# A change to a kernel

A Trainium2 kernel in raw Bass. Each change is traced through the code before it is run; then its result is given, and at the end why.

## The inputs

From the reference program:

~~~python
kernel_name = 'mk_hybrid_d1_jaxref_r8_20dd0f'
~~~

The reference program's inputs, by name, type and shape:

~~~text
L0_attn_a_x: float32 [16, 256, 128]
L0_attn_a_Wq: float32 [128, 128]
L0_attn_a_bq: float32 [128]
L0_attn_a_Wk: float32 [128, 128]
L0_attn_a_bk: float32 [128]
L0_attn_a_Wv: float32 [128, 128]
L0_attn_a_bv: float32 [128]
L0_attn_a_Wo: float32 [128, 128]
L0_attn_a_bo: float32 [128]
L0_attn_b_c_attn_w: float32 [128, 384]
L0_attn_b_c_attn_b: float32 [384]
L0_attn_b_c_proj_w: float32 [128, 128]
L0_attn_b_c_proj_b: float32 [128]
L0_ffn_gate_w: float32 [64, 128]
L0_ffn_gate_bias: float32 [64]
L0_ffn_Wg: float32 [64, 88, 128]
L0_ffn_Wu: float32 [64, 88, 128]
L0_ffn_Wd: float32 [64, 128, 88]
L0_ffn_Sg: float32 [176, 128]
L0_ffn_Su: float32 [176, 128]
L0_ffn_Sd: float32 [128, 176]
~~~

## The kernel

This version passes the check below. Parts that the changes do not touch are left out, as marked.

~~~python
from contextlib import ExitStack
import numpy as np
import concourse.bass as bass
from concourse import mybir
F32 = mybir.dt.float32
F32R = mybir.dt.float32r
F16 = mybir.dt.float16
BF16 = mybir.dt.bfloat16
I32 = mybir.dt.int32
ACT = mybir.ActivationFunctionType
ALU = mybir.AluOpType
AX = mybir.AxisListType
P = 128
D = 128
# ... lines 15 to 19 left out
HEADS, HD = 16, 8
QUADS = HEADS // 4
EXPERTS, INNER = 64, 88
# ... lines 23 to 28 left out
NEG = -1.0e30
SCALE = 1.0 / float(np.sqrt(HD))
NSUBS = TOKENS // P
PAIRS = NSUBS // 2
U32 = mybir.dt.uint32
RUN = 4
TAIL = 2 * P
HALF = P // 2
SLOTS = 5
LOCAL = 304
LOCAL_PAD = 320
TILE_RUNS = 32
MTILES = 368
MGROUPS = MTILES // 4
DUMP = MTILES * TILE_RUNS
RUN_ROWS = DUMP + PAIRS * P
XS, WS, HS, TS = 64.0, 16.0, 16.0, 64.0
GUW = 4 * INNER
YS = 16.0
# ... lines 48 to 64 stand in the diff
                                channel_multiplier=-1))
        then(pool.memset(quadrant(g.same_half, h, h), 1.0))
        for k in range(2):
            t = quadrant(g.same_expert, h, k)
# ... lines 69 to 110 stand in the diff
                if n < NTILES:
                    if n >= C:
                        pe.wait_ge(squared, n - C + 1)
                        pe.wait_ge(normed, n - C + 1)
                    pe.matmul(centre[n % C], g.centre[:], g.x_res[:, n * TILE:(n + 1) * TILE], start=True,
                              stop=True).then_inc(centred, 1)
# ... lines 117 to 122 left out
                if logits and n >= 4:
                    m = n - 4
                    pe.wait_ge(hi_ready, m + 1)
                    pe.wait_ge(lo_ready, m + 1)
                    for s in range(NSUB):
                        k = m * NSUB + s
                        out = g.bank[4 + k // 8][:, (k % 8) * EXPERTS:(k % 8 + 1) * EXPERTS]
                        at = slice(k * P, (k + 1) * P)
                        pe.matmul(out, g.xh[:, at], g.gate16[:, 0, :], start=True, stop=False)
# ... lines 132 to 137 stand in the diff
            for n in range(NTILES + 2):
                if n < NTILES:
                    act.wait_ge(centred, n + 1)
                    if n >= 2:
                        act.wait_ge(var_ready, n - 1)
                    act.activation(sq[:, n % 2, :], centre[n % C], ACT.Square).then_inc(squared, 1)
                if 1 <= n <= NTILES:
                    m = n - 1
                    act.wait_ge(var_ready, m + 1)
                    if m >= 2:
                        act.wait_ge(rstd_ready, m - 1)
                    act.activation(log[:, m % 2, :], var[m % V], ACT.Ln, bias=g.ln_eps[:, 0:1]).then_inc(log_ready, 1)
                    act.wait_ge(log_ready, m + 1)
# ... lines 151 to 156 stand in the diff
                if n < NTILES:
                    dve.wait_ge(rstd_ready, n + 1)
                    dve.wait_ge(centred, n + 1)
                    if n >= 3:
                        dve.wait_ge(hi_ready, n - 2)
                        dve.wait_ge(lo_ready, n - 2)
                    dve.tensor_tensor(xn[:, n % 3, :], centre[n % C], rstd[:, n % 2, :], ALU.mult).then_inc(normed, 1)
                if n >= 1:
                    m = n - 1
                    at = slice(m * TILE, (m + 1) * TILE)
# ... lines 167 to 179 stand in the diff
        sem = g.sems(tag)
        N = NSUBS * EXPERTS
        scores = g.scores
        choice = sb("choice", [P, N])
        work = sb("work", [P, N])
        work2 = sb("work2", [P, N])
# ... lines 186 to 195 left out
        (runs, before, ends, start4, both, upto, base, delta, block64) = (
            sb(n, [P, PAIRS]) for n in ("runs", "before", "ends", "start4", "both", "upto", "base", "delta", "block64"))
# ... lines 198 to 203 left out
        (scored, chain, turned, copied, picked_ready, ranked, counted, runs_ready, nth_ready, nthT_ready, placed,
         tiles_ready, tile0_ready, halves_ready, wT_ready, wT_copied, owner_ready, parts_ready, passed_ready,
         passed_sum, found_ready, placed_by_half) = (
             sem(n) for n in ("scored", "chain", "turned", "copied", "picked_ready", "ranked", "counted", "runs_ready",
# ... lines 208 to 217 left out
        block = ctx.enter_context(nc.Block())
        @block.scalar
        def _(act):
            for k in range(4):
                i = act.activation(scores[:, k * 512:(k + 1) * 512], g.bank[4 + k], ACT.Sigmoid, scale=1.0 / (XS * WS))
                i.then_inc(scored, 1)
            for k in range(8):
                act.wait_ge(turned, k + 1)
                act.activation(g.xw[:, 4 * k:4 * k + 4, :].rearrange("p b c -> p (b c)"), g.bank[k % 4].bitcast(F16),
                               ACT.Copy).then_inc(copied, 1)
            for h, dst in enumerate((g.w_hi, g.w_lo)):
                for u in range(2):
                    act.wait_ge(wT_ready, 2 * h + u + 1)
                    act.activation(dst[:, 8 * u:8 * u + 8, :].rearrange("p q t -> p (q t)"),
                                   g.bank[(6 + u, u)[h]].bitcast(F16), ACT.Copy).then_inc(wT_copied, 1)
        @block.vector
        def _(dve):
            steps = [0]
            def link(ins):
                steps[0] += 1
                ins.then_inc(chain, 1)
                dve.wait_ge(chain, steps[0])
# ... lines 240 to 284 left out
            dve.tensor_scalar(picked[:], work[:], NEG / 2, None, ALU.is_lt).then_inc(picked_ready, 1)
# ... lines 286 to 294 left out
            dve.tensor_scalar(runs[:], runs[:], ROUND, None, ALU.subtract).then_inc(runs_ready, 1)
# ... lines 296 to 310 left out
            dve.tensor_scalar(tiles[:], tiles[:], ROUND, None, ALU.subtract).then_inc(tiles_ready, 1)
            link(dve.tensor_tensor(base[:], upto[:], both[:], ALU.subtract))
            link(dve.tensor_tensor(base[:], ps_first, base[:], ALU.add))
            dve.tensor_tensor(base[:], base[:], before[:], ALU.subtract).then_inc(placed, 1)
            link(dve.tensor_tensor(w3, w3, total[:].unsqueeze(2).to_broadcast([P, NSUBS, EXPERTS]), ALU.mult))
            hi, lo = (halves[:, h, :, :].rearrange("p q m -> p (q m)") for h in range(2))
            link(dve.tensor_copy(hi, work[:]))
            dve.tensor_tensor(lo, work[:], hi, ALU.subtract).then_inc(halves_ready, 1)
# ... lines 319 to 323 left out
            dve.tensor_scalar(passed[:], g.ramp[0:EXPERTS, :], tile1[0:EXPERTS, 0:1], None, ALU.is_ge).then_inc(passed_ready, 1)
# ... lines 325 to 359 left out
        def _(pe):
# ... lines 361 to 391 left out
            pe.matmul(ps_tile0, g.earlier[:], tiles[:], start=True, stop=True).then_inc(tile0_ready, 1)
# ... lines 393 to 401 left out
            pe.matmul(ps_passed, g.ones16[0:EXPERTS, 0:1], passed[:], start=True, stop=True).then_inc(passed_sum, 1)
# ... lines 403 to 413 left out
def dispatch(nc, g, tag):
    with ExitStack() as ctx:
        def sb(n, s, d=F32): return ctx.enter_context(nc.sbuf_tensor(f"{tag}_{n}", s, d))
        sem = g.sems(tag)
# ... lines 418 to 423 left out
        (offsets_ready, pick_ready, rows_ready, sent_act, sent_dve, gate_up, silu_done, h_ready, hh_ready, hl_ready,
         down_done, added, nth4_ready) = (sem(n) for n in (
             "offsets_ready", "pick_ready", "rows_ready", "sent_act", "sent_dve", "gate_up", "silu_done", "h_ready",
             "hh_ready", "hl_ready", "down_done", "added", "nth4_ready"))
        padded = sem("padded")
        written = [sem(f"written{k}") for k in range(6)]
# ... lines 430 to 441 left out
        block = ctx.enter_context(nc.Block())
# ... lines 443 to 572 left out
        def _(pool):
            for k in range(K):
                q, c = divmod(k, SLOTS)
                wait_sent(pool, k)
                pool.indirect_dma_start(
                    out=g.x_table, out_offset=bass.IndirectOffsetOnAxis(ap=g.row[:, q, c:c + 1].bitcast(U32), axis=0),
                    in_=sent[:, k % 6, :], in_offset=None).then_inc(written[k % 6], 16)
            for k in range(6):
                pool.wait_ge(written[k], 16 * ((K - k + 5) // 6))
def experts(nc, g, tag):
    with ExitStack() as ctx:
        def sb(n, s, d=F32): return ctx.enter_context(nc.sbuf_tensor(f"{tag}_{n}", s, d))
        sem = g.sems(tag)
# ... lines 586 to 596 left out
        loaded = [sem(f"loaded{k}") for k in range(4)]
        stored = [sem(f"stored{k}") for k in range(4)]
        G = MGROUPS
        block = ctx.enter_context(nc.Block())
        @block.sync
        def _(sp):
            def load(s):
                sp.dma_start(xg[s % 4][:], g.x_table[s * P:(s + 1) * P, :]).then_inc(loaded[s % 4], 16)
            def store(s):
                sp.wait_ge(y_ready, s + 1)
                rows = g.y_table[s * P:(s + 1) * P, :].rearrange("(i r) (j d) -> j r i d", r=TILE_RUNS, d=2 * D)
                for j in range(RUN):
                    sp.dma_start(rows[j], y[s % 4][j * TILE_RUNS:(j + 1) * TILE_RUNS, :, :, :].rearrange("r i h d -> r i (h d)")).then_inc(stored[s % 4], 16)
            for s in range(4):
                load(s)
            for s in range(G):
                if s + 4 < G:
                    sp.wait_ge(turned, s + 1)
                    load(s + 4)
                if s >= 4:
                    store(s - 4)
            for s in range(G - 4, G):
                store(s)
            for k in range(4):
                sp.wait_ge(stored[k], 16 * RUN * (G // 4))
        @block.tensor
        def _(pe):
            at = [None] * G
            def part(tensor, start, n):
# ... lines 626 to 694 left out
        def _(act):
            for s in range(G + 2):
                if s < G:
                    act.wait_ge(turned, s + 1)
                    if s >= 3:
                        act.wait_ge(up_done, s - 2)
                    act.activation(xT[s % 3][:].rearrange("p h j r -> p (h j r)"), ps_T[s % 2].bitcast(F16),
                                   ACT.Copy).then_inc(xT_ready, 1)
                if 1 <= s <= G:
                    m = s - 1
                    act.wait_ge(gate_done, m + 1)
                    if m >= 3:
                        act.wait_ge(hl_ready, m - 2)
                    act.activation(h[m % 3][:], ps_gate[m % 2][0:INNER, :], ACT.Silu, scale=1.0 / (XS * WS)).then_inc(silu_done, 1)
                if s >= 2:
                    m = s - 2
                    act.wait_ge(h_ready, m + 1)
                    if m >= 3:
                        act.wait_ge(down_done, m - 2)
                    act.activation(hh[m % 3][:], h[m % 3][:], ACT.Copy).then_inc(hh_ready, 1)
        @block.vector
        def _(dve):
            for s in range(G + 4):
                if 1 <= s <= G:
                    m = s - 1
                    dve.wait_ge(up_done, m + 1)
                    dve.wait_ge(silu_done, m + 1)
                    dve.scalar_tensor_tensor(h[m % 3][:], ps_up[m % 2][0:INNER, :], HS / (XS * WS), h[m % 3][:], ALU.mult,
                                             ALU.mult).then_inc(h_ready, 1)
                if s >= 4:
                    m = s - 4
                    dve.wait_ge(down_done, m + 1)
                    if m >= 4:
                        dve.wait_ge(stored[m % 4], 16 * RUN * (m // 4))
                    out = ps_out[m % 2].rearrange("p (i d) -> p i d", d=D)
                    dve.tensor_scalar(y[m % 4][:, :, 0, :], out, YS / (WS * HS), None, ALU.mult).then_inc(yh_ready, 1)
                    dve.wait_ge(yh_ready, m + 1)
                    dve.scalar_tensor_tensor(y[m % 4][:, :, 1, :], out, YS / (WS * HS), y[m % 4][:, :, 0, :], ALU.mult,
                                             ALU.subtract).then_inc(y_ready, 1)
        @block.gpsimd
        def _(pool):
            for m in range(G):
                pool.wait_ge(hh_ready, m + 1)
                pool.wait_ge(h_ready, m + 1)
                if m >= 3:
                    pool.wait_ge(down_done, m - 2)
                pool.tensor_tensor(hl[m % 3][:], h[m % 3][:], hh[m % 3][:], ALU.subtract).then_inc(hl_ready, 1)
def combine(nc, g, tag, out_dram):
    with ExitStack() as ctx:
        def sb(n, s, d=F32): return ctx.enter_context(nc.sbuf_tensor(f"{tag}_{n}", s, d))
        sem = g.sems(tag)
# ... lines 746 to 757 left out
        block = ctx.enter_context(nc.Block())
        @block.gpsimd
        def _(pool):
            def fetch(out, q, slot):
                return pool.indirect_dma_start(
                    out=out.rearrange("p j h d -> p (j h d)"), out_offset=None, in_=g.y_table,
                    in_offset=bass.IndirectOffsetOnAxis(ap=g.row[:, q, slot:slot + 1].bitcast(U32), axis=0))
            for q in range(PAIRS):
                if q >= 2:
                    pool.wait_ge(tail_summed, q - 1)
                fetch(tails[:, q % 2], q, 4).then_inc(tail_read[q % 2], 16)
                for b in (2 * q, 2 * q + 1):
                    if b >= 3:
                        pool.wait_ge(summed, b - 2)
                    for c in range(2):
                        fetch(rows[:, b % 3, c], q, 2 * (b % 2) + c).then_inc(read[2 * (b % 3) + c], 16)
# ... lines 774 to 828 left out
        def _(act):
            def copy_block(b):
                act.wait_ge(block_made, b + 1)
                if b >= 2:
                    act.wait_ge(block_back, b - 1)
                act.activation(weight[:, b % 2, :, :], ps_block[b % 2].rearrange("p (k t) -> p k t", k=3)[:, 1:3, :],
                               ACT.Copy).then_inc(block_copied, 1)
            for q in range(PAIRS):
                act.wait_ge(tail_made, q + 1)
                if q >= 1:
                    act.wait_ge(tail_back, q)
                act.activation(weight_t[:], ps_tail[:, P:3 * P].rearrange("p (k t) -> p k t", k=2), ACT.Copy).then_inc(tail_copied, 1)
                copy_block(2 * q)
                copy_block(2 * q + 1)
# ... lines 843 to 868 left out
            def _(sp):
                for n in range(NTILES):
                    at = slice(n * TILE, (n + 1) * TILE)
                    sp.wait_ge(added, NSUB * (n + 1))
                    sp.dma_start(out_dram[:, at], g.x_res[:, at]).then_inc(stored, 16)
                sp.wait_ge(stored, 16 * NTILES)
def flow_attention(nc, g, ins, tag):
    with ExitStack() as ctx:
        def sb(n, s, d=F32): return ctx.enter_context(nc.sbuf_tensor(f"{tag}_{n}", s, d))
        sem = g.sems(tag)
        w16 = sb("w16", [P, 2, 3 * D], F16)
# ... lines 880 to 921 left out
        block = ctx.enter_context(nc.Block())
# ... lines 923 to 928 left out
        def _(sp):
# ... lines 930 to 935 left out
            for i in range(N):
# ... lines 937 to 940 left out
                sp.dma_start(d_stage[:], ins["wd"][i * COLS:(i + 1) * COLS, :].rearrange("(e p) d -> p e d", p=INNER)).then_inc(w_loaded, 16)
                if i == 0:
                    sp.wait_ge(cleared, 1)
                for k in range(ZERO_PER):
                    rows = slice((i * ZERO_PER + k) * P, (i * ZERO_PER + k + 1) * P)
                    sp.dma_start(g.x_table[rows, :], zero[:]).then_inc(zeroed, 16)
            for k in range(PAIRS):
                rows = slice(DUMP + k * P, DUMP + (k + 1) * P)
                sp.dma_start(g.y_table[rows, :], zero[:]).then_inc(zeroed, 16)
            sp.wait_ge(zeroed, 16 * (ZERO_PER * N + PAIRS))
# ... lines 951 to 1022 left out
        def _(act):
# ... lines 1024 to 1026 left out
            act.activation(w16[:, 0, :], g.wqkv_a[:], ACT.Copy, scale=WS).then_inc(hi_made, 1)
            def take(i):
# ... lines 1029 to 1031 left out
                act.activation(qk[:, i % 2, :, :].rearrange("p s d -> p (s d)"), ps_qk, ACT.Sigmoid, scale=1.0 / (XS * WS)).then_inc(qk_ready, 1)
                act.activation(v[:, i % 2, :, :].rearrange("p s d -> p (s d)"), ps_v, ACT.Copy, scale=1.0 / (XS * WS)).then_inc(v_copied, 1)
# ... lines 1034 to 1042 left out
            act.activation(sd_stage[:], sd_stage[:], ACT.Copy, scale=WS).then_inc(s_scaled, 1)
# ... lines 1044 to 1046 left out
            act.activation(g.sd[:, :, 0:D], sd_stage[:], ACT.Copy).then_inc(s_hi, 1)
            for i in range(N + 2):
                done = i - 2
                if done >= 0:
# ... lines 1051 to 1053 left out
                    act.activation(oT[:], ps_oT, ACT.Copy).then_inc(oT_copied, 1)
                if i < N:
# ... lines 1056 to 1068 left out
                    act.activation(d_stage[:], d_stage[:], ACT.Copy, scale=WS).then_inc(w_scaled, 1)
# ... lines 1070 to 1072 left out
                    act.activation(g.wd[0][:, i * PER:(i + 1) * PER, :], d_stage[:], ACT.Copy).then_inc(w_hi, 1)
        @block.vector
        def _(dve):
            steps = [0]
            def link(ins):
                steps[0] += 1
                ins.then_inc(chain, 1)
                dve.wait_ge(chain, steps[0])
# ... lines 1081 to 1084 left out
            def heads(ap):
                return ap.rearrange("p s (h d) -> p s h d", d=HD)
            def mix(j, s):
# ... lines 1088 to 1096 left out
                dve.tensor_tensor(dots[1][:].rearrange("p (h m d) -> p h m d", m=HD, d=HD),
                                  ps_kv[s % 2].rearrange("p (h m d) -> p h m d", m=HD, d=HD), q4, ALU.mult).then_inc(mixed, 1)
# ... lines 1099 to 1101 left out
            dve.scalar_tensor_tensor(w16[:, 1, :], g.wqkv_a[:], WS, w16[:, 0, :], ALU.mult, ALU.subtract).then_inc(w16_ready, 1)
            dve.tensor_tensor(bias16[32:33, :], bias[32:33, :], bias_hi[32:33, :], ALU.subtract).then_inc(w16_ready, 1)
# ... lines 1104 to 1157 left out
        def _(pool):
            pool.memset(bias[:], 0.0).then_inc(unit_ready, 1)
            pool.memset(unit[:], XS * WS).then_inc(unit_ready, 1)
            pool.memset(eps[:], FLOW_EPS).then_inc(unit_ready, 1)
            pool.memset(zero[:], 0.0).then_inc(cleared, 1)
            def heads(ap):
# ... lines 1164 to 1166 left out
            for i in range(N):
# ... lines 1168 to 1170 left out
                pool.tensor_tensor(heads(vi), heads(vi), over_head(comp[:]), ALU.mult).then_inc(vs_ready, 1)
                pool.wait_ge(vs_ready, i + 1)
                for s in range(4):
                    n = 4 * i + s
                    if s == 2:
# ... lines 1176 to 1178 left out
                        pool.tensor_tensor(heads(qs[:, i % 2, :, :]), heads(qk[:, i % 2, :, 0:D]), over_head(alloc[:]), ALU.mult).then_inc(qs_ready, 1)
# ... lines 1180 to 1182 left out
                    v4 = v[:, i % 2, s, :].rearrange("p (h m) -> p h m", m=HD).unsqueeze(3).to_broadcast([P, HEADS, HD, HD])
                    k4 = qk[:, i % 2, s, D:2 * D].rearrange("p (h d) -> p h d", d=HD).unsqueeze(2).to_broadcast([P, HEADS, HD, HD])
                    pool.tensor_tensor(kv[:, n % 6, :].rearrange("p (h m d) -> p h m d", m=HD, d=HD), v4, k4, ALU.mult).then_inc(kv_ready, 1)
                if i == 0:
                    pool.wait_ge(s_hi, 1)
                    for k in range(2):
                        a = 2 * k * INNER
                        pool.tensor_tensor(g.sgu[:, :, a + INNER:a + 2 * INNER], by_expert(s_stage[:, k, :]),
                                           g.sgu[:, :, a:a + INNER], ALU.subtract)
                    pool.tensor_tensor(g.sd[:, :, D:2 * D], sd_stage[:], g.sd[:, :, 0:D], ALU.subtract)
                pool.wait_ge(w_hi, i + 1)
                for k in range(2):
                    pool.tensor_tensor(g.gu[2 * k + 1][:, i * PER:(i + 1) * PER, :], by_expert(w_stage[k][:]),
                                       g.gu[2 * k][:, i * PER:(i + 1) * PER, :], ALU.subtract).then_inc(w_lo, 1)
                pool.tensor_tensor(g.wd[1][:, i * PER:(i + 1) * PER, :], d_stage[:],
# ... lines 1198 to 1256 stand in the diff
        sem = g.sems(tag)
        q_st, k_st = sb("q_st", [P, 4, QUADS, SEQ], F16), sb("k_st", [P, 4, QUADS, SEQ], F16)
        plain = sb("plain", [P, 2, TILE])
        parts = sb("parts", [P, 2, 3, TILE], F16)
        fixed = sb("fixed", [P, 2, TILE], F16)
        vv = sb("vv", [P, 2, 4, HEADS, 32])
        prob = [sb(f"prob{k}", [P, 4, AREA]) for k in range(3)]
        neg = sb("neg", [P, 2, 3, HEADS])
        maxrows = sb("maxrows", [P, 2, 2, QUADS, P], F16)
# ... lines 1266 to 1270 left out
        ps_av = g.bank[6]
        ps_x = g.bank[7]
        (s_ready, m_ready, link, mrow_ready, mT_ready, q_ready, sT_ready, p_ready, masked, av_ready, av_copied, turned,
         inverted, o_ready, oT_ready, oT_copied, proj_ready, added, qk_raw, qk_plain, split, v_raw, v_ready, cleared) = (
             sem(n) for n in ("s_ready", "m_ready", "link", "mrow_ready", "mT_ready", "q_ready", "sT_ready", "p_ready",
                              "masked", "av_ready", "av_copied", "turned", "inverted", "o_ready", "oT_ready", "oT_copied",
                              "proj_ready", "added", "qk_raw", "qk_plain", "split", "v_raw", "v_ready", "cleared"))
        fixed_stored, split_hi = sem("fixed_stored"), sem("split_hi")
        stored = [sem(f"stored{k}") for k in range(2)]
        loaded = [sem(f"loaded{k}") for k in range(4)]
        B = BATCH
        UNITS = 4 * B
        SLOTS = UNITS + 8 + 2 + 8
        block = ctx.enter_context(nc.Block())
# ... lines 1285 to 1312 left out
        def vacated(engine, use):
            n = place[use] - 3
            if n >= 0:
                engine.wait_ge(m_ready if uses[n][0] == "first" else p_ready, uses[n][1] + 1)
# ... lines 1317 to 1331 left out
        def _(sp):
            sp.wait_ge(cleared, 3)
            def rows_of(parity, k, r):
                return g.qk_dram[parity, k].rearrange("h (i r d) t -> r (h i) d t", r=4, d=HD)[r]
            for k in range(2):
                for u in range(2):
                    sp.dma_start(rows_of(u, k, 3), fixed[:, k, :]).then_inc(fixed_stored, 16)
            sp.wait_ge(fixed_stored, 64)
            def store(n):
                for k in range(2):
                    sp.wait_ge(split, 2 * n + k + 1)
                    for r in range(3):
                        sp.dma_start(rows_of(n % 2, k, r), parts[:, k, r, :]).then_inc(stored[n % 2], 16)
            def load(b):
                n, c = divmod(b, 2)
                sp.wait_ge(stored[n % 2], 96 * (n // 2 + 1))
                if b >= 4:
                    sp.wait_ge(sT_ready, 2 * 4 * (b - 3))
                for k, dst in enumerate((q_st, k_st)):
                    src = g.qk_dram[n % 2, k].rearrange("h p t -> p h t")
                    sp.dma_start(dst[:, b % 4, :, :], src[:, :, c * SEQ:(c + 1) * SEQ]).then_inc(loaded[b % 4], 16)
# ... lines 1353 to 1362 left out
        def _(pool):
# ... lines 1364 to 1366 left out
            pool.memset(vv[:, :, :, :, HD:], 0.0).then_inc(cleared, 1)
            pool.wait_ge(cleared, 4)
            pool.memset(vv[:, :, :, :, HD], 1.0).then_inc(cleared, 1)
            def halves(n, k):
                hi = (1, 0)[k]
# ... lines 1372 to 1377 left out
                pool.tensor_tensor(parts[:, k, 1 - hi, :], plain[:, k, :], parts[:, k, 2, :], ALU.subtract).then_inc(split, 1)
            for k in range(2):
                halves(0, k)
            for k in range(SLOTS):
                u = k - 8
                if 0 <= u < UNITS:
                    pool.wait_ge(p_ready, 2 * u + 2)
                    for c in range(0, 3, 2):
                        blk = prob[u % 3][:, :, c * P:(c + 1) * P]
                        m = pool.affine_select(out=blk, in_=blk, compare_op=ALU.is_ge, fill=0.0, base=0,
                                               pattern=[[0, 4], [1, P]], channel_multiplier=-1)
# ... lines 1389 to 1394 left out
        def _(pe):
# ... lines 1396 to 1404 left out
            def work(job):
                own_bank(job)
                kind, n = job[0], job[1]
                if kind == "raw":
                    x = slice(n * TILE, (n + 1) * TILE)
                    three(ps_x, g.w16[:, 0, job[2], :], g.w16[:, 1, job[2], :], g.xh[:, x], g.xl[:, x]).then_inc(qk_raw, 1)
# ... lines 1411 to 1432 left out
                else:
                    pe.wait_ge(oT_copied, n + 1)
                    pe.matmul(ps_x[:, 0:SEQ], g.wo_b[:], oT[:], start=True, stop=True).then_inc(proj_ready, 1)
            for k in range(2):
                work(("raw", 0, k))
            for k in range(SLOTS):
                for half in range(2):
                    pair = (2 * half, 2 * half + 1)
                    if k < UNITS:
                        b, h = divmod(k, 4)
                        out = banks(("first", 2 * k + half))
                        if h == 0 and half == 0:
                            pe.wait_ge(loaded[b % 4], 16 * 2 * (b // 4 + 1))
# ... lines 1446 to 1485 left out
        def _(act):
            act.wait_ge(cleared, 5)
            def work(job):
                kind, n = job[0], job[1]
                if kind == "raw":
# ... lines 1491 to 1493 left out
                    act.activation(plain[:, job[2], :], ps_x, ACT.Identity, bias=g.bqk[:, job[2]:job[2] + 1],
                                   scale=1.0 / (XS * WS)).then_inc(qk_plain, 1)
                elif kind == "value":
# ... lines 1497 to 1499 left out
                    act.activation(vv[:, n % 2, :, :, 0:HD], ps_x.rearrange("p (s h d) -> p s h d", s=4, d=HD), ACT.Copy,
                                   scale=1.0 / (XS * WS)).then_inc(v_ready, 1)
                elif kind == "turn_o":
# ... lines 1503 to 1505 left out
                    act.activation(oT[:], ps_x[:, 0:SEQ], ACT.Copy).then_inc(oT_copied, 1)
            for k in range(2):
                work(("raw", 0, k))
            for k in range(SLOTS):
                for half in range(2):
                    u = k - 8
                    if 0 <= u < UNITS:
# ... lines 1513 to 1515 left out
                        act.activation(prob[u % 3][:, 2 * half:2 * half + 2, :], banks(("second", 2 * u + half))[:, :, 0:AREA],
                                       ACT.Exp, scale=SCALE).then_inc(p_ready, 1)
                    u = k - 10
                    if half == 1 and 0 <= u < UNITS and u % 2 == 1:
# ... lines 1520 to 1523 left out
                        act.activation(avT[:, b % 2, h - 1:h + 1, :].rearrange("p h t -> p (h t)"), ps_av, ACT.Copy).then_inc(av_copied, 1)
# ... lines 1525 to 1528 left out
        def _(dve):
            steps = [0]
            def chained(ins):
                steps[0] += 1
                ins.then_inc(link, 1)
                dve.wait_ge(link, steps[0])
            def work(job):
# ... lines 1536 to 1540 left out
                elif kind == "turn":
# ... lines 1542 to 1548 left out
                    dve.reciprocal(inv[:], av[:, :, HD]).then_inc(inverted, 1)
                    dve.wait_ge(inverted, 2 * n + t + 1)
                    dve.tensor_tensor(
                        o[:, n % 2, t, :].rearrange("p (n d) -> p n d", d=HD), av[:, :, 0:HD],
                        inv[:].unsqueeze(2).to_broadcast([P, HEADS, HD]), ALU.mult).then_inc(o_ready, 1)
                elif kind == "out":
                    dve.wait_ge(proj_ready, n + 1)
                    x = g.x_res[:, n * SEQ:(n + 1) * SEQ]
                    dve.scalar_tensor_tensor(x, ps_x[:, 0:SEQ], g.bo_sum[:, 0:1], x, ALU.add, ALU.add).then_inc(added, 1)
# ... lines 1558 to 1580 left out
def setup(nc, g, ins, tag, first):
    with ExitStack() as ctx:
        sem = g.sems(tag)
        loaded, made, inverted = sem("loaded"), sem("made"), sem("inverted")
        iota = ctx.enter_context(nc.sbuf_tensor(f"{tag}_iota", [P, 4 * 2 * HEADS], I32))
        normal_step, loads = [], []
        gate_hi, gate_lo = sem("gate_hi"), sem("gate_lo")
        block = ctx.enter_context(nc.Block())
        @block.sync
        def _(sp):
            pairs = [(g.x_res[:], ins["xT"]), (g.gate_wT[:], ins["gate_wT"]),
                     (g.gate_bias[:], ins["gate_bias"].partition_broadcast(P)),
                     (g.lower8[:], ins["lower8"].partition_broadcast(P))] if first else []
            pairs += [
                     (g.wqkv_a[:], ins["wqkv_a"]), (g.wo_a[:], ins["wo_a"]),
                     (g.bo_a[:], ins["bo_a"])]
            for dst, src in pairs:
                sp.dma_start(dst, src).then_inc(loaded, 16)
            sp.wait_ge(loaded, 16 * len(pairs))
            loads.append(len(pairs))
        @block.gpsimd
        def _(pool):
            k = [0]
            def then(ins):
                k[0] += 1
                ins.then_inc(made, 1)
                pool.wait_ge(made, k[0])
            then(pool.memset(g.ones[:], 1.0))
            then(pool.memset(g.ones_d[:], 1.0 / D))
            then(pool.memset(g.ln_eps[:], LN_EPS))
            then(pool.memset(g.ident_f[:], 1.0))
            then(pool.affine_select(out=g.ident[:], in_=g.ident_f[:], compare_op=ALU.is_equal, fill=0.0, base=0,
                                    pattern=[[-1, P]], channel_multiplier=1))
            then(pool.affine_select(out=g.tri[:], in_=g.ident_f[:], compare_op=ALU.is_ge, fill=0.0, base=0,
                                    pattern=[[1, P]], channel_multiplier=-1))
            then(pool.tensor_copy(g.ident16[:], g.ident[:]))
            then(pool.tensor_tensor(g.centre[:], g.ident[:], g.ones_d[:], ALU.subtract))
            then(pool.iota(iota[:], pattern=[[P, 2], [0, 4 * HEADS]], base=1, channel_multiplier=1))
            then(pool.tensor_copy(g.normal[:].rearrange("p s h -> p (s h)"), iota[:]))
            normal_step.append(k[0])
        @block.vector
        def _(dve):
            dve.wait_ge(made, normal_step[0])
            dve.reciprocal(g.inv_normal[:], g.normal[:]).then_inc(inverted, 1)
            dve.wait_ge(gate_hi, 1)
            dve.scalar_tensor_tensor(g.gate16[:, 1, :], g.gate_wT[:], WS, g.gate16[:, 0, :], ALU.mult, ALU.subtract).then_inc(gate_lo, 1)
        @block.scalar
        def _(act):
            act.wait_ge(loaded, 16 * loads[0])
            act.activation(g.gate16[:, 0, :], g.gate_wT[:], ACT.Copy, scale=WS).then_inc(gate_hi, 1)
def build(nc, ins, outT):
    with ExitStack() as ctx:
        g = Shared()
        g.ctx = ctx
        g.held = []
        def sems(tag):
            def sem(n):
                g.held.append(nc.alloc_semaphore(name=f"{tag}_{n}"))
                return g.held[-1]
            return sem
        g.sems = sems
        def sb(n, s, d=F32): return ctx.enter_context(nc.sbuf_tensor(n, s, d))
        g.psum = ctx.enter_context(nc.psum_tensor("psum", [P, 8 * 512], F32))
        g.bank = [g.psum[:, k * 512:(k + 1) * 512] for k in range(8)]
# ... lines 1645 to 1650 stand in the diff
        g.ones16, g.tri16 = sb("ones16", [P, P], F16), sb("tri16", [P, P], F16)
        g.ramp, g.minus4 = sb("ramp", [P, MTILES]), sb("minus4", [P, LOCAL_PAD], F16)
        g.local_run, g.spare_run = sb("local_run", [P, SLOTS]), sb("spare_run", [P, PAIRS])
        g.gu = [sb(f"gu{k}", [P, EXPERTS, INNER], F16) for k in range(4)]
        g.wd = [sb(f"wd{k}", [INNER, EXPERTS, D], F16) for k in range(2)]
        g.sgu, g.sd = sb("sgu", [P, SHARED_UNITS, GUW], F16), sb("sd", [INNER, SHARED_UNITS, 2 * D], F16)
        g.x_table = nc.dram_tensor("x_table", [RUN_ROWS, RUN * 2 * D], F16, kind="Internal").ap()
        g.y_table = nc.dram_tensor("y_table", [RUN_ROWS, RUN * 2 * D], F16, kind="Internal").ap()
        g.qk_dram = nc.dram_tensor("qk_scratch", [2, 2, QUADS, P, TILE], F16, kind="Internal").ap()
        def constants(c2, tag):
            def sc(n, s, d=F32): return c2.enter_context(nc.sbuf_tensor(f"{tag}_{n}", s, d))
# ... lines 1662 to 1664 left out
        def moe(tag, out_dram):
            with ExitStack() as c3:
                def sk(n, s, d=F32): return c3.enter_context(nc.sbuf_tensor(f"{tag}_{n}", s, d))
                g.xh, g.xl = sk("xh", [P, TOKENS], F16), sk("xl", [P, TOKENS], F16)
                g.scores = sk("scores", [P, NSUBS * EXPERTS])
                weights = g.scores[:].bitcast(F16)
                g.w_hi = weights[:, 0:PAIRS * P].rearrange("p (q t) -> p q t", t=P)
                g.w_lo = weights[:, PAIRS * P:].rearrange("p (q t) -> p q t", t=P)
                g.xw = sk("xw", [P, NSUBS, 2 * D], F16)
                g.place = sk("place", [P, PAIRS, P], F16)
                g.owner = sk("owner", [P, PAIRS, LOCAL_PAD], F16)
                g.row = sk("row", [P, PAIRS, SLOTS], I32)
                g.expert = sk("expert", [1, 2 * MTILES], I32)
                layernorm(nc, g, f"{tag}_ln", True)
# ... lines 1679 to 1682 left out
            nc.all_engine_barrier()
            nc.clear_and_free_semaphores(g.held)
            nc.all_engine_barrier()
            g.held = []
        with ExitStack() as keep:
            constants(keep, "flow")
# ... lines 1689 to 1704 stand in the diff
    f = np.float32
    def cat(*x): return np.ascontiguousarray(np.concatenate(x, axis=0))
    cw, cb = np.asarray(a["L0_attn_b_c_attn_w"]), np.asarray(a["L0_attn_b_c_attn_b"])
    def stack(w, b, ones):
        ws, bs = np.zeros((D, QUADS, 4, 4, HD), f), np.zeros((QUADS, 4, 4, HD), f)
        for r in range(3):
            ws[:, :, :, r, :] = w.reshape(D, QUADS, 4, HD)
            bs[:, :, r, :] = b.reshape(QUADS, 4, HD)
        if ones:
            bs[:, :, 3, 0:2] = 1.0
        return ws.reshape(D, QUADS, P), np.ascontiguousarray(bs.reshape(QUADS, P).T)
    wq, bq = stack(cw[:, 0:D], cb[0:D], False)
    wk, bk = stack(cw[:, D:2 * D], cb[D:2 * D], True)
    split = np.zeros((4, 4, HD, 4), f)
# ... lines 1719 to 1737 left out
def kernel(**inputs):
# ... lines 1739 to 1741 left out
    arrays, ins = {}, {}
    for name, a in lay_out(inputs).items():
        arrays[f"in_{name}_dram"] = a
        ins[name] = nc.dram_tensor(f"in_{name}_dram", a.shape, mybir.dt.from_np(a.dtype), kind="ExternalInput").ap()
# ... lines 1746 to 1749 left out
~~~

## The check

Each version is built for the chip and then run in the instruction-level simulator with its race detector on. The run must end, and the outputs must be finite and agree with the reference within bounds. A version can fail by a data race, a semaphore race, a deadlock, NaN or inf, wrong values, a read of memory that it has not written, or a refusal by the build. The simulator fills memory that was never written with NaN and refuses most reads of bytes that still belong to an earlier tile. The race detector takes semaphore waits and drains, with what follows from them, as order. Queue order serves between TensorE's matmuls and transposes, except in the row-tile case below; on another engine it does not order a compute instruction's write after an earlier compute instruction's read, whatever the distance. It also counts as data races, when nothing orders them, two engines on one PSUM bank and 32-partition quadrant, reads included; two matmuls from different row tiles of one tiling mode into one bank and quadrant; and two Pool instructions in which different Q7 cores both read or both write the same 16 partitions, the cores being counted from each operand's start partition. A wait on an engine's compute instruction covers its earlier compute instructions. Most reads of SBUF or PSUM bytes last written under another tensor's name are refused, padding included.

## Change 1, to the kernel above

~~~diff
--- before.py
+++ after.py
@@ -48,17 +48,18 @@
 ROUND = 12582912.0
 class Shared:
     pass
-def moe_constants(pool, g, made, iota):
-    steps = [0]
+def moe_constants(pool, g, made, iota, steps, part):
     def then(ins):
         steps[0] += 1
         ins.then_inc(made, 1)
         pool.wait_ge(made, steps[0])
     def quadrant(t, a, b):
         return t[a * EXPERTS:(a + 1) * EXPERTS, b * EXPERTS:(b + 1) * EXPERTS]
-    for t in (g.earlier, g.same_expert, g.first_half, g.same_half):
-        then(pool.memset(t[:], 0.0))
-    for h in range(2):
+    if part == 0:
+        for t in (g.earlier, g.same_expert, g.first_half, g.same_half):
+            then(pool.memset(t[:], 0.0))
+    if part in (1, 2):
+        h = part - 1
         t = quadrant(g.earlier, h, h)
         then(pool.memset(t, 1.0))
         then(pool.affine_select(out=t, in_=t, compare_op=ALU.is_gt, fill=0.0, base=0, pattern=[[1, EXPERTS]],
@@ -69,42 +70,68 @@
             then(pool.memset(t, 1.0))
             then(pool.affine_select(out=t, in_=t, compare_op=ALU.is_equal, fill=0.0, base=0,
                                     pattern=[[-1, EXPERTS]], channel_multiplier=1))
-    t = quadrant(g.first_half, 0, 1)
-    then(pool.memset(t, 1.0))
-    then(pool.affine_select(out=t, in_=t, compare_op=ALU.is_equal, fill=0.0, base=0, pattern=[[-1, EXPERTS]],
-                            channel_multiplier=1))
-    then(pool.memset(g.ones16[:], 1.0))
-    then(pool.memset(g.tri16[:], 1.0))
-    then(pool.affine_select(out=g.tri16[:], in_=g.tri16[:], compare_op=ALU.is_ge, fill=0.0, base=0,
-                            pattern=[[1, P]], channel_multiplier=-1))
-    then(pool.iota(iota[:], pattern=[[1, MTILES]], base=0, channel_multiplier=0))
-    then(pool.tensor_copy(g.ramp[:], iota[:]))
-    then(pool.tensor_scalar(g.minus4[:], iota[:, 0:LOCAL_PAD], -float(RUN) / EXPERTS, None, ALU.mult))
-    then(pool.iota(iota[:, 0:SLOTS], pattern=[[0, SLOTS]], base=0, channel_multiplier=1))
-    then(pool.tensor_copy(g.local_run[:], iota[:, 0:SLOTS]))
-    for k in (1, 3):
-        then(pool.tensor_scalar(g.local_run[:, k:k + 1], g.local_run[:, 0:1], float(P), None, ALU.add))
-    then(pool.tensor_scalar(g.local_run[:, 4:5], g.local_run[:, 0:1], float(HALF), -float(HALF), ALU.is_ge, ALU.mult))
-    then(pool.tensor_tensor(g.local_run[:, 4:5], g.local_run[:, 4:5], g.local_run[:, 0:1], ALU.add))
-    then(pool.tensor_scalar(g.local_run[:, 4:5], g.local_run[:, 4:5], float(TAIL), None, ALU.add))
-    then(pool.iota(iota[:, 0:PAIRS], pattern=[[P, PAIRS]], base=DUMP, channel_multiplier=1))
-    then(pool.tensor_copy(g.spare_run[:], iota[:, 0:PAIRS]))
-def layernorm(nc, g, tag, logits, constants=False):
+    if part == 3:
+        t = quadrant(g.first_half, 0, 1)
+        then(pool.memset(t, 1.0))
+        then(pool.affine_select(out=t, in_=t, compare_op=ALU.is_equal, fill=0.0, base=0, pattern=[[-1, EXPERTS]],
+                                channel_multiplier=1))
+    if part == 4:
+        then(pool.memset(g.ones16[:], 1.0))
+        then(pool.memset(g.tri16[:], 1.0))
+        then(pool.affine_select(out=g.tri16[:], in_=g.tri16[:], compare_op=ALU.is_ge, fill=0.0, base=0,
+                                pattern=[[1, P]], channel_multiplier=-1))
+    if part == 5:
+        then(pool.iota(iota[:], pattern=[[1, MTILES]], base=0, channel_multiplier=0))
+        then(pool.tensor_copy(g.ramp[:], iota[:]))
+        then(pool.tensor_scalar(g.minus4[:], iota[:, 0:LOCAL_PAD], -float(RUN) / EXPERTS, None, ALU.mult))
+    if part == 6:
+        then(pool.iota(iota[:, 0:SLOTS], pattern=[[0, SLOTS]], base=0, channel_multiplier=1))
+        then(pool.tensor_copy(g.local_run[:], iota[:, 0:SLOTS]))
+        for k in (1, 3):
+            then(pool.tensor_scalar(g.local_run[:, k:k + 1], g.local_run[:, 0:1], float(P), None, ALU.add))
+    if part == 7:
+        then(pool.tensor_scalar(g.local_run[:, 4:5], g.local_run[:, 0:1], float(HALF), -float(HALF), ALU.is_ge, ALU.mult))
+        then(pool.tensor_tensor(g.local_run[:, 4:5], g.local_run[:, 4:5], g.local_run[:, 0:1], ALU.add))
+        then(pool.tensor_scalar(g.local_run[:, 4:5], g.local_run[:, 4:5], float(TAIL), None, ALU.add))
+        then(pool.iota(iota[:, 0:PAIRS], pattern=[[P, PAIRS]], base=DUMP, channel_multiplier=1))
+        then(pool.tensor_copy(g.spare_run[:], iota[:, 0:PAIRS]))
+def layernorm(nc, g, tag, logits, ins=None, masks=False):
     with ExitStack() as ctx:
         def sb(n, s, d=F32): return ctx.enter_context(nc.sbuf_tensor(f"{tag}_{n}", s, d))
         sem = g.sems(tag)
         sq, log, rstd = (sb(n, [P, 2, TILE]) for n in ("sq", "log", "rstd"))
         xn = sb("xn", [P, 3, TILE])
-        iota = sb("iota", [P, MTILES], I32) if constants else None
+        first = ins is not None
         centre, var = g.bank[0:3], g.bank[3:4] if logits else g.bank[3:5]
         C, V = len(centre), len(var)
         centred, squared, var_ready, log_ready, rstd_ready, normed, hi_ready, lo_ready = (
             sem(n) for n in ("centred", "squared", "var_ready", "log_ready", "rstd_ready", "normed", "hi_ready", "lo_ready"))
         if logits:
             logits_ready = sem("logits_ready")
-        if constants:
+        if first or masks:
             made = sem("made")
+        if first:
+            iota = sb("iota", [P, MTILES], I32)
+            stacked = [sb(n, [P, QUADS, P]) for n in ("wq", "wk")]
+            wv, bv = sb("wv", [P, D]), sb("bv", [P, 1])
+            heads = [w[:].rearrange("p h (i r d) -> p h i r d", r=4, d=HD)[:, :, :, 0, :] for w in stacked]
+            loaded, weights_hi, bias_sum, weights_lo = (
+                sem(n) for n in ("loaded", "weights_hi", "bias_sum", "weights_lo"))
+            LOADS = 6 + 2 * QUADS * 4
         block = ctx.enter_context(nc.Block())
+        if first:
+            @block.sync
+            def _(sp):
+                pairs = [(stacked[0][:], ins["wq_b"]), (stacked[1][:], ins["wk_b"]), (wv[:], ins["wv_b"]), (g.wo_b[:], ins["wo_b"]),
+                         (g.bo_b[:], ins["bo_b"]), (bv[:], ins["bv_b"].rearrange("o d -> d o"))]
+                for h in range(QUADS):
+                    for i in range(4):
+                        at = h * 32 + i * HD
+                        for k, name in enumerate(("bq_b", "bk_b")):
+                            pairs.append((g.bqk[at:at + HD, k:k + 1], ins[name][32 * i:32 * i + HD, h:h + 1]))
+                for dst, src in pairs:
+                    sp.dma_start(dst, src, allow_slow_non_contiguous=True).then_inc(loaded, 16)
+                sp.wait_ge(loaded, 16 * LOADS)
         @block.tensor
         def _(pe):
             for n in range(NTILES + 4):
@@ -132,6 +159,9 @@
                         pe.matmul(out, g.xh[:, at], g.gate16[:, 1, :], start=False, stop=False)
                         mm = pe.matmul(out, g.xl[:, at], g.gate16[:, 0, :], start=False, stop=True)
                     mm.then_inc(logits_ready, 1)
+            if first:
+                pe.wait_ge(loaded, 16 * LOADS)
+                pe.matmul(g.bank[5][:, 0:1], g.wo_b[:], bv[:], start=True, stop=True).then_inc(bias_sum, 1)
         @block.scalar
         def _(act):
             act.preload_act_table_set("natural_log_exp_and_others")
@@ -151,6 +181,11 @@
                     if m >= 2:
                         act.wait_ge(normed, m - 1)
                     act.activation(rstd[:, m % 2, :], log[:, m % 2, :], ACT.Exp, scale=-0.5).then_inc(rstd_ready, 1)
+            if first:
+                act.wait_ge(loaded, 16 * LOADS)
+                for k in range(2):
+                    act.activation(g.w16[:, 0, k, :].rearrange("p (h i d) -> p h i d", h=QUADS, d=HD), heads[k], ACT.Copy, scale=WS)
+                act.activation(g.w16[:, 0, 2, :], wv[:], ACT.Copy, scale=WS).then_inc(weights_hi, 1)
         @block.vector
         def _(dve):
             for n in range(NTILES + 1):
@@ -167,13 +202,35 @@
                     dve.wait_ge(normed, m + 1)
                     dve.wait_ge(hi_ready, m + 1)
                     dve.scalar_tensor_tensor(g.xl[:, at], xn[:, m % 3, :], XS, g.xh[:, at], ALU.mult, ALU.subtract).then_inc(lo_ready, 1)
+            if first:
+                dve.wait_ge(weights_hi, 1)
+                for k in range(2):
+                    hi, lo = (g.w16[:, n, k, :].rearrange("p (h i d) -> p h i d", h=QUADS, d=HD) for n in range(2))
+                    for h in range(QUADS):
+                        dve.scalar_tensor_tensor(lo[:, h], heads[k][:, h], WS, hi[:, h], ALU.mult, ALU.subtract)
+                dve.scalar_tensor_tensor(g.w16[:, 1, 2, :], wv[:], WS, g.w16[:, 0, 2, :], ALU.mult, ALU.subtract)
+                dve.wait_ge(bias_sum, 1)
+                dve.tensor_tensor(g.bo_sum[:], g.bank[5][:, 0:1], g.bo_b[:], ALU.add).then_inc(weights_lo, 1)
         @block.gpsimd
         def _(pool):
+            steps = [0]
+            def then(ins):
+                steps[0] += 1
+                ins.then_inc(made, 1)
+                pool.wait_ge(made, steps[0])
             for m in range(NTILES):
+                if first:
+                    if m >= 1:
+                        pool.wait_ge(hi_ready, m)
+                    moe_constants(pool, g, made, iota, steps, m)
+                if masks and m == 0:
+                    then(pool.tensor_copy(g.ident_b[:], g.ident[:]))
+                    then(pool.memset(g.mask_key[:], 0.0))
+                    edge = g.mask_key[:].rearrange("p (c k) -> p c k", k=P)[:, 0:3:2, :]
+                    then(pool.affine_select(out=edge, in_=edge, compare_op=ALU.is_ge, fill=NEG, base=0,
+                                            pattern=[[0, 2], [-1, P]], channel_multiplier=1))
                 pool.wait_ge(normed, m + 1)
                 pool.tensor_scalar(g.xh[:, m * TILE:(m + 1) * TILE], xn[:, m % 3, :], XS, None, ALU.mult).then_inc(hi_ready, 1)
-            if constants:
-                moe_constants(pool, g, made, iota)
 def routing(nc, g, tag):
     with ExitStack() as ctx:
         def sb(n, s, d=F32): return ctx.enter_context(nc.sbuf_tensor(f"{tag}_{n}", s, d))
@@ -1198,59 +1255,6 @@
                                    g.wd[0][:, i * PER:(i + 1) * PER, :], ALU.subtract).then_inc(w_lo, 1)
 KEYS = 64.0
 AREA = 3 * P
-def softmax_setup(nc, g, ins, tag):
-    with ExitStack() as ctx:
-        def sb(n, s, d=F32): return ctx.enter_context(nc.sbuf_tensor(f"{tag}_{n}", s, d))
-        sem = g.sems(tag)
-        loaded, made, hi_ready, lo_ready, bias_sum = (sem(n) for n in ("loaded", "made", "hi_ready", "lo_ready", "bias_sum"))
-        stacked = [sb(n, [P, QUADS, P]) for n in ("wq", "wk")]
-        wv, bv = sb("wv", [P, D]), sb("bv", [P, 1])
-        block = ctx.enter_context(nc.Block())
-        heads = [w[:].rearrange("p h (i r d) -> p h i r d", r=4, d=HD)[:, :, :, 0, :] for w in stacked]
-        @block.sync
-        def _(sp):
-            pairs = [(stacked[0][:], ins["wq_b"]), (stacked[1][:], ins["wk_b"]), (wv[:], ins["wv_b"]), (g.wo_b[:], ins["wo_b"]),
-                     (g.bo_b[:], ins["bo_b"]), (bv[:], ins["bv_b"].rearrange("o d -> d o"))]
-            for h in range(QUADS):
-                for i in range(4):
-                    at = h * 32 + i * HD
-                    for k, name in enumerate(("bq_b", "bk_b")):
-                        pairs.append((g.bqk[at:at + HD, k:k + 1], ins[name][32 * i:32 * i + HD, h:h + 1]))
-            for dst, src in pairs:
-                sp.dma_start(dst, src, allow_slow_non_contiguous=True).then_inc(loaded, 16)
-            sp.wait_ge(loaded, 16 * len(pairs))
-        @block.gpsimd
-        def _(pool):
-            k = [0]
-            def then(ins):
-                k[0] += 1
-                ins.then_inc(made, 1)
-                pool.wait_ge(made, k[0])
-            then(pool.tensor_copy(g.ident_b[:], g.ident[:]))
-            then(pool.memset(g.mask_key[:], 0.0))
-            m = g.mask_key[:].rearrange("p (c k) -> p c k", k=P)[:, 0:3:2, :]
-            then(pool.affine_select(out=m, in_=m, compare_op=ALU.is_ge, fill=NEG, base=0,
-                                    pattern=[[0, 2], [-1, P]], channel_multiplier=1))
-        @block.scalar
-        def _(act):
-            act.wait_ge(loaded, 16 * 38)
-            for k in range(2):
-                act.activation(g.w16[:, 0, k, :].rearrange("p (h i d) -> p h i d", h=QUADS, d=HD), heads[k], ACT.Copy, scale=WS)
-            act.activation(g.w16[:, 0, 2, :], wv[:], ACT.Copy, scale=WS).then_inc(hi_ready, 1)
-        @block.vector
-        def _(dve):
-            dve.wait_ge(hi_ready, 1)
-            for k in range(2):
-                hi, lo = (g.w16[:, n, k, :].rearrange("p (h i d) -> p h i d", h=QUADS, d=HD) for n in range(2))
-                for h in range(QUADS):
-                    dve.scalar_tensor_tensor(lo[:, h], heads[k][:, h], WS, hi[:, h], ALU.mult, ALU.subtract)
-            dve.scalar_tensor_tensor(g.w16[:, 1, 2, :], wv[:], WS, g.w16[:, 0, 2, :], ALU.mult, ALU.subtract)
-            dve.wait_ge(bias_sum, 1)
-            dve.tensor_tensor(g.bo_sum[:], g.bank[0][:, 0:1], g.bo_b[:], ALU.add).then_inc(lo_ready, 1)
-        @block.tensor
-        def _(pe):
-            pe.wait_ge(loaded, 16 * 38)
-            pe.matmul(g.bank[0][:, 0:1], g.wo_b[:], bv[:], start=True, stop=True).then_inc(bias_sum, 1)
 def softmax_attention(nc, g, tag):
     with ExitStack() as ctx:
         def sb(n, s, d=F32): return ctx.enter_context(nc.sbuf_tensor(f"{tag}_{n}", s, d))
@@ -1645,6 +1649,7 @@
         g.x_res = sb("x_res", [P, TOKENS])
         g.gate_wT, g.gate_bias, g.lower8 = sb("gate_wT", [P, EXPERTS]), sb("gate_bias", [P, EXPERTS]), sb("lower8", [P, 64])
         g.wo_b, g.bo_b = sb("wo_b", [P, D]), sb("bo_b", [P, 1])
+        g.w16, g.bqk, g.bo_sum = sb("w16", [P, 2, 3, D], F16), sb("bqk", [P, 2]), sb("bo_sum", [P, 1])
         g.ones, g.ones_d, g.ident, g.ident16, g.ln_eps = sb("ones", [P, P]), sb("ones_d", [P, P]), sb("ident", [P, P]), sb("ident16", [P, P], F16), sb("ln_eps", [P, 1])
         g.earlier, g.same_expert, g.first_half, g.same_half = (sb(n, [P, P]) for n in ("earlier", "same_expert", "first_half", "same_half"))
         g.centre, g.gate16 = sb("centre", [P, P]), sb("gate16", [P, 2, EXPERTS], F16)
@@ -1689,16 +1694,14 @@
             def sf(n, s, d=F32): return keep.enter_context(nc.sbuf_tensor(f"flow_{n}", s, d))
             g.xh, g.xl = sf("xh", [P, TOKENS], F16), sf("xl", [P, TOKENS], F16)
             setup(nc, g, ins, "flow_setup", True)
-            layernorm(nc, g, "flow_ln", False, constants=True)
+            layernorm(nc, g, "flow_ln", False, ins)
             flow_attention(nc, g, ins, "flow")
         moe("moe1", None)
         with ExitStack() as keep:
             def sa(n, s, d=F32): return keep.enter_context(nc.sbuf_tensor(f"attn_{n}", s, d))
             g.xh, g.xl = sa("xh", [P, TOKENS], F16), sa("xl", [P, TOKENS], F16)
-            g.w16, g.bqk, g.bo_sum = sa("w16", [P, 2, 3, D], F16), sa("bqk", [P, 2]), sa("bo_sum", [P, 1])
             g.ident_b, g.mask_key = sa("ident_b", [P, P], BF16), sa("mask_key", [P, 3 * P], BF16)
-            softmax_setup(nc, g, ins, "attn_setup")
-            layernorm(nc, g, "attn_ln", False)
+            layernorm(nc, g, "attn_ln", False, masks=True)
             softmax_attention(nc, g, "attn")
         moe("moe2", outT)
 def lay_out(a):
~~~

### Trace

1. Hunks in order.
- `moe_constants` gains `steps` and `part`; its body is cut into parts 0 to 7. It touches g.earlier, same_expert, first_half, same_half, ones16, tri16, ramp, minus4, local_run, spare_run and iota.
- `layernorm` takes `ins` and `masks`. With `first` it allocates iota, two stacked [P, 4, 128] tensors, wv, bv and four semaphores, and adds a sync stream of loads.
- PE adds one matmul into bank 5. ACT adds three Copies into g.w16[:, 0]. DVE adds nine subtractions into g.w16[:, 1] and the sum into g.bo_sum.
- Pool calls one part per tile, or builds ident_b and mask_key at tile 0.
- `softmax_setup` goes away.
- `build` moves w16, bqk and bo_sum from the attention scope to the global one.
- The two callers change.

2. Do all parts run? `for m in range(NTILES)` passes m as part, so NTILES must be at least 8. Scores are four banks of 512, so NSUBS * 64 = 2048 and NSUBS = 32, giving TOKENS = 4096. `ps_x` is one bank and is read as a TILE-wide operand, and it is viewed as s=4 blocks of 128, so TILE = 512 and NTILES = 8. Parts 0 to 7 are each called once, in the old order. Part 0 zeroes, parts 1 and 2 do h = 0 and h = 1 with `h = part - 1`, and the body lines kept from the old loop sit at the same indentation under the new `if`. The old statement list is covered without a gap.

3. Does the step count survive being split? `steps` is one list made in the Pool function and passed in; each `then` increments it and waits `made` for that count. After part 0 it stands at 4, part 1 goes on with 5. Only Pool increments `made`, each time followed by its own wait, so no wait can be met by a different increment. Part 5 writes iota, and part 6 overwrites its first columns only after the minus4 copy has been waited for. Part 7 reads `local_run[:, 0:1]` from part 6 and reuses iota after the local_run copy; all are chained.

4. Pool cores: `quadrant` with a = 1 starts at partition 64, where the cores are counted from the operand's start. The Trainium skill's GPSIMD page says consecutive Pool instructions are no barrier between cores. At m = 2, the xh write of tile 1 precedes the constants; `pool.wait_ge(hi_ready, m)` waits for 2, which that write supplies. The last constant of part 2 is waited on before xh tile 2 is issued. At m = 7 the wait is for 7, supplied by tile 6. At m = 0 there is no earlier Pool instruction in this block; the setup block ended with `then` waits. Both sides of each part are fenced.

5. Can the longer Pool turn deadlock? The constants wait on nothing but Pool's own increments. DVE at n waits `hi_ready, n - 2`; Pool for tile m waits `normed, m + 1`. For n = 3 DVE needs hi_ready 1, which needs normed 1, already issued. At n = 8, DVE needs normed 8 and hi_ready 8, both reachable. Only time is added.

6. Load count: pairs hold 6 entries plus 4 * 4 * 2 = 32, together 38. `LOADS = 6 + 2 * QUADS * 4` = 38. All waits on `loaded` ask for 608, the full sum, so no partial count is used. That fits the DMA page of the Trainium skill, where only the full increment says data landed.
The bqk rows are h * 32 + i * 8 with 8 each, so 128 partitions in two columns are written.

7. Who orders the weight reads? ACT waits for 608, reads heads and wv, writes g.w16[:, 0], and increments weights_hi on the third Copy; that covers the two before it. DVE waits weights_hi 1, then reads heads, wv and g.w16[:, 0]; the loads follow through ACT's wait. PE waits 608 before reading wo_b and bv. DVE waits bias_sum before bank 5 and bo_b, so those loads follow through PE. The nine DVE outputs are disjoint (k, h, and value), with no same-engine read of them. None of these is open.

8. Bank 5: in this call logits is False, so `centre` is banks 0 to 2 and `var` is banks 3 and 4. The logits matmuls into `g.bank[4 + k // 8]` are skipped. Bank 5 therefore has one writer, PE, and one reader, DVE, joined by bias_sum. The matmul has start=True, so stale accumulate bits do not matter. Column 0 is both written and read. The operands are fp32 in SBUF, PSUM and [P, 1] slices, the same kinds as the removed block used. No collision here.

9. Do the moved results live to the attention phase? w16, bqk and bo_sum are now allocated in `build`'s scope alongside wo_b and bo_b, which were already there, so their bytes are not recycled by flow or moe1. flow_attention's `w16` is a local tensor named with its tag, a different tensor. No printed line of flow_attention or moe writes g.w16, g.bqk, g.bo_sum, g.wo_b or g.bo_b; many lines there are left out.
The stacked tensors end with the layernorm scope, and all their readers are in that Block.

10. Masks: ident_b and mask_key are allocated before `layernorm(..., masks=True)`. At m == 0 the copy, memset and in-place affine_select are each waited for, before xh tile 0. g.ident was made in setup and is global. `made` exists because `first or masks`. For the moe calls both are false, so neither `made` nor `iota` is touched. The inner `then(ins)` shadows the parameter only inside itself, while the sync function still sees the outer dictionary. The loop's m is not overwritten because the view is named `edge`.

11. The removed block took with it its own loaded, made, hi_ready, lo_ready and bias_sum semaphores; no remaining printed line waits on them. weights_lo, like lo_ready before, is awaited by no one; the consumer comes two Blocks and the moe barriers later.

12. Space: the global growth is 1536 + 8 + 4 bytes, padding aside, during flow and moe. The total there depends on left-out tensors and cannot be formed. layernorm's own scope gains 4096 + 516 bytes beside xh and xl, but without the moe buffers; stage totals are again unprinted. Four more semaphores join the held list in the first phase, against the 256 on the core, of which some are reserved; the printed names stay under that.

13. Weighing: no ordering, bounds or value fault was found. What remains is memory in the left-out moe or flow tensors (H), a small growth. The riskiest new access is DVE's read of bank 5 and bo_b, closed by `dve.wait_ge(bias_sum, 1)` behind `pe.wait_ge(loaded, 16 * LOADS)`. The Pool quadrant writes between xh tiles come next, closed by `pool.wait_ge(hi_ready, m)`. The forecast is a pass.

Verdict before the run: it passes the check (chance of passing: 88 in 100).

### Result

The version passed the check. It also gave the right result on a Trainium2 chip.

## Why change 1 passed

A near version failed with a data race:

~~~text
RaceCondition: Serialization hazard (Pool instruction with Q7 core 4 writing SBUF partitions 64-79 then Pool instruction with Q7 core 0 writing SBUF partitions 64-79): the earlier instruction is Pool instruction #28 and engine Pool is only synchronized with Pool instructions through #27 when the current instruction issues; two Q7 cores both reading, or both writing, the same 16 SBUF partitions at the same time can corrupt data and hang the Pool engine (seen on trn2 hardware). Make the Pool engine wait for the earlier instruction's completion before it issues the current one.
Earlier instruction:
[cut]
~~~

From that version to this one:

~~~diff
--- before.py
+++ after.py
@@ -221,4 +221,6 @@
             for m in range(NTILES):
                 if first:
+                    if m >= 1:
+                        pool.wait_ge(hi_ready, m)
                     moe_constants(pool, g, made, iota, steps, m)
                 if masks and m == 0:
~~~

The change puts `moe_constants` between the xh writes on Pool. Its quadrant writes for `a = 1` start at partition 64, where Q7 core 0 does the work. The xh write `pool.tensor_scalar(g.xh[:, m * TILE:(m + 1) * TILE], ...)` starts at partition 0, so there core 4 writes partitions 64-79.

What keeps the two apart is `if m >= 1: pool.wait_ge(hi_ready, m)`. Each xh write increments `hi_ready`, so before part m is issued the wait needs tile m-1's write complete.

The near version lacked only those two lines, and its run reports core 4 writing partitions 64-79, then core 0 writing them, with Pool synchronized only through #27 while the earlier instruction is #28. The message does not print the operands. The pair is likely the xh write of tile 1 and the first half-1 quadrant memset, `quadrant(g.earlier, h, h)` in part 2.

The rule is the message's: two cores both writing the same 16 partitions need a wait for the earlier instruction's completion. The page's warning that consecutive Pool instructions are no barrier between cores agrees. In the old layout the constants ran after the last xh write, as a single unsplit call with no xh write after them; that call had no `hi_ready` wait, but it began with four memsets that start at partition 0, on the same cores as the xh write, and their `made` waits cover the xh write before the first quadrant write at partition 64.

The trace in hindsight. The forecast was right. Step 4 decided it: it counted cores from the start partition, placed the quadrant writes at partition 64 after the xh write of tile 1, and closed them with `pool.wait_ge(hi_ready, m)`; the near version's failure confirms that line is needed. No step that bears on the result is false; step 11's "two Blocks" leaves out moe1's own Blocks, such as its layernorm, which only adds order. Step 6's 38 loads recount as 6 + 32, and step 9's local `w16` is indeed another tensor. Steps 9 and 12 rested on left-out lines: that nothing else overwrites the moved tensors, and that space suffices; the build and correct outputs settle both. Step 13 ranked the bank 5 read above the quadrant writes as riskiest, yet the near run shows the latter was the place.

To carry over. When Pool work on operands starting at partition 64 is interleaved with full-height Pool writes, check that each switch has a wait that covers the earlier instruction's completion, counting Q7 cores from each operand's start partition.
